# A change to a kernel

A Trainium2 kernel in raw Bass for eight cores. Each change is traced through the code before it is run; then its result is given, and at the end why.

## The inputs

From the reference program:

~~~python
kernel_name = 'mk_adj_resnorm_d2_adj_r2_3b35c4'
~~~

The reference program's inputs, by name, type and shape, before any split over the cores:

~~~text
x: float32 [8192, 128]
adj: float32 [8192, 8192]
L0_gnn_W: float32 [128, 128]
L1_gnn_W: float32 [128, 256]
L1_gnn_b: float32 [128]
~~~

## The kernel

This version passes the check below. Parts that the changes do not touch are left out, as marked.

~~~python
from contextlib import ExitStack
import numpy as np
import concourse.bass as bass
from concourse import mybir
F32 = mybir.dt.float32
I32 = mybir.dt.int32
U32 = mybir.dt.uint32
BF16 = mybir.dt.bfloat16
ALU = mybir.AluOpType
ACT = mybir.ActivationFunctionType
X_AXIS = mybir.AxisListType.X
P = 128
CORES = 8
N = 8192
D = 128
NT = N // P
OWN = N // CORES
OWN_TILES = OWN // P
NEEDED_TILES = 13
TILES = OWN_TILES + NEEDED_TILES
BANK = 512
EXT = 2
FEAT = D + EXT
ROW_FEAT = FEAT + 1
BITS = 16
FOLDED = N // BITS
MASK_PARTS = 2
# ... lines 28 to 35 left out
EDGE_TILES = 5
TILE_SLOTS = 3
UNUSED = 8 * 128
COLUMN_BIAS = 127 * FOLDED
TOP_BIT = -(1 << 23)
PAY = 5
LIST_PAY = 3
LIST_SLOTS = 3 * TOP
ROW_SLOTS = 3
PAIR = 2
UNITS = [(t, min(t + PAIR, TILES)) for t in range(0, TILES, PAIR)]
OWN_UNITS = OWN_TILES // PAIR
# ... lines 48 to 54 stand in the diff
LISTS = ((1, (OWN_TILES, OWN_TILES + 4)), (OWN_UNITS - 1, (OWN_TILES + 4, TILES)))
GROUP_ROOM = 8
# ... lines 57 to 66 stand in the diff
QUARTERS = 4
# ... lines 68 to 78 stand in the diff
DEN_EPS = 1e-10
CLIP = float(np.float32(1.0) - np.float32(EPS))
ATANH_CLIP = float(np.arctanh(np.float64(np.float32(CLIP))))
SERIES_BELOW = 0.25
# ... lines 83 to 85 left out
def build(nc, adj, adj_own, columns, own_columns, x, own_x, x_t, diag_in, w0, w1_t, bias, own_ids, out):
    with ExitStack() as ctx:
# ... lines 88 to 91 left out
        def sem(name):
            return ctx.enter_context(nc.semaphore(name))
        f0 = nc.dram_tensor("f0", (N, ROW_FEAT), F32, kind="Internal").ap()
        x1_all = nc.dram_tensor("x1_all", (N, D), F32, kind="Internal").ap()
# ... lines 96 to 101 stand in the diff
        x1_own = x_rows[:, 0:OWN_TILES]
        feats = shared[:, 0:NT * ROW_FEAT].rearrange("p (t f) -> p t f", f=ROW_FEAT)
        sums = sb("sums", [P, RING, ROW_FEAT])
        squares = sb("squares", [P, GROUP_ROOM, D])
        scratch = squares[:].rearrange("p t d -> p (t d)")
        words = sb("words", [P, TILES, FOUND])
        fixed = sb("fixed", [P, PAIR, FOUND], I32)
        span_base = sb("span_base", [P, PAIR, FOUND])
        group_1 = fixed[:].bitcast(F32)
        exponent = sb("exponent", [P, PAIR, FOUND], I32)
        top_bit = sb("top_bit", [P, PAIR, FOUND], I32)
        rest = sb("rest", [P, PAIR, FOUND])
# ... lines 114 to 146 left out
        diag = sb("diag", [P, NT])
# ... lines 148 to 167 left out
        before = sb("before", [P, P])
        fold_weights = sb("fold_weights", [P, BITS, P], BF16)
# ... lines 170 to 178 left out
        st0 = weighted[:].rearrange("p e r -> p (e r)")[:, 0:12 * NT].rearrange("p (c t) -> p c t", t=NT)
        scale = st0[:, 6]
        trouble = sb("trouble", [P, 5 + len(LISTS)])
        all_rest = scratch[:, 0:TILES * FOUND]
        all_top = onehots[:].rearrange("p s l -> p (s l)").bitcast(F32)[:, 0:TILES * FOUND]
# ... lines 184 to 189 left out
        no_weights = fold_weights[:, 0]
        p_fold = ps("p_fold", [P, 2 * BANK])
        p_h = ps("p_h", [P, OWN])
        p_pack = ps("p_pack", [P, BANK])
        p_late = ps("p_late", [P, 2 * BANK])
# ... lines 195 to 201 stand in the diff
        fold_weights_ready = sem("fold_weights_ready")
        weights_landed = sem("weights_landed")
        diag_landed = sem("diag_landed")
        linear_weights_landed = sem("linear_weights_landed")
        own_ids_landed = sem("own_ids_landed")
        x_cols_landed = [sem(f"x_cols_landed{q}") for q in range(QUARTERS)]
        mx_ready = sem("mx_ready")
        mx_copied = sem("mx_copied")
        x_squared = sem("x_squared")
        x_norms_added = sem("x_norms_added")
        mx_squared = sem("mx_squared")
        setup_norms_sq = sem("setup_norms_sq")
        setup_norms = sem("setup_norms")
        setup_ratio = sem("setup_ratio")
        setup_log = sem("setup_log")
        setup_angle = sem("setup_angle")
# ... lines 218 to 223 stand in the diff
        row_landed = [sem(f"row_landed{s}") for s in range(ROW_SLOTS)]
        mask_ready = sem("mask_ready")
        mask_folded = sem("mask_folded")
        words_found = sem("words_found")
        counts_ready = sem("counts_ready")
        prefix_ready = sem("prefix_ready")
# ... lines 230 to 252 left out
        dve_step = sem("dve_step")
# ... lines 254 to 301 left out
            def done(self, dve, instruction):
                self.n += 1
                instruction.then_inc(self.step, 1)
                dve.wait_ge(self.step, self.n)
        def wide(stat, width=D):
            return stat.unsqueeze(2).to_broadcast([P, stat.shape[1], width])
        def fused(result, a, scalar, b, op_a, op_b):
            return nc.vector.scalar_tensor_tensor(out=result, in0=a, scalar=scalar, in1=b, op0=op_a, op1=op_b)
        def artanh(dve, steps, c, ratio_out, ratio_sem):
            num, den = ratio_out
            steps.done(dve, nc.vector.tensor_scalar(den, c, -1.0, 1.0, ALU.mult, ALU.add))
            steps.done(dve, nc.vector.reciprocal(den, den))
            fused(num, c, 1.0, den, ALU.add, ALU.mult).then_inc(ratio_sem, 1)
        def artanh_series(dve, steps, c, t, result):
            steps.done(dve, nc.vector.tensor_tensor(t, c, c, ALU.mult))
            steps.done(dve, nc.vector.tensor_scalar(result, t, SERIES[0], None, ALU.mult))
            for coefficient in SERIES[1:]:
                steps.done(dve, fused(result, result, coefficient, t, ALU.add, ALU.mult))
            steps.done(dve, fused(result, result, 1.0, c, ALU.add, ALU.mult))
        def artanh_end(dve, steps, c, log, t2, result):
            steps.done(dve, fused(t2, log, -0.5, t2, ALU.mult, ALU.add))
            steps.done(dve, fused(t2, c, SERIES_BELOW, t2, ALU.is_lt, ALU.mult))
            steps.done(dve, fused(result, log, 0.5, t2, ALU.mult, ALU.add))
        def refine_root(dve, steps, square, root, t):
            steps.done(dve, nc.vector.reciprocal(t, root))
            steps.done(dve, fused(t, t, 0.5, square, ALU.mult, ALU.mult))
            steps.done(dve, fused(root, root, 0.5, t, ALU.mult, ALU.add))
        def moments(dve, steps, data, mean, var, var_sem):
# ... lines 330 to 340 left out
            nc.vector.tensor_scalar(var, var, 1.0 / D, EPS, ALU.mult, ALU.add).then_inc(var_sem, 1)
        def normalize(dve, steps, data, mean, var, std, t1, tile, factor=None):
# ... lines 343 to 346 left out
            for t in range(data.shape[1]):
                last = nc.vector.tensor_scalar(tile(t), data[:, t], mean[:, t:t + 1], t1[:, t:t + 1],
                                               ALU.subtract, ALU.mult)
            return last
        class Nodes:
            def __init__(self, sems, n, at, x):
                self.sems, self.n, self.tiles = sems, n, at.stop - at.start
# ... lines 354 to 361 left out
            def two_mean(self, dve, steps):
# ... lines 363 to 372 left out
                for k, (floor, op) in enumerate(((1.0, ALU.mult), (0.0, ALU.max))):
                    for t in range(self.tiles):
                        i = nc.vector.scalar_tensor_tensor(out=squares[:, t], in0=self.a[:, t], scalar=floor,
                                                           in1=self.a[:, t], op0=op, op1=ALU.mult,
                                                           accum_out=self.squared[:, k, t:t + 1])
# ... lines 378 to 383 left out
            def artanh_begin(self, dve, steps):
# ... lines 385 to 388 left out
                artanh(dve, steps, self.clipped, (self.log, self.s1), self.sems.ratio_ready)
# ... lines 390 to 404 left out
            def tanh_relu(self, act):
                act.wait_ge(self.sems.relu_norm, self.n)
                nc.scalar.activation(self.tanh, self.relu_norm, ACT.Tanh).then_inc(self.sems.relu_tanh, 1)
# ... lines 408 to 423 left out
        def half_tiles(h):
            return slice(h * OWN_TILES // HALVES, (h + 1) * OWN_TILES // HALVES)
        def store(engine, ready, h, stored):
            engine.wait_ge(ready, h + 1)
            tiles = half_tiles(h)
            engine.dma_start(out.rearrange("(t p) d -> p t d", p=P)[:, tiles], y_out[:, tiles]).then_inc(stored, 16)
# ... lines 430 to 432 left out
            k = t - OWN_TILES
            return (first_held[:, k] if k < FIRST_ROOM else last_held[:, k - FIRST_ROOM]), columns_landed[k], 16
        groups = [Nodes(sparse, n + 1, ring(a, b), x_rows[:, a:b]) for n, (a, b) in enumerate(GROUPS)]
# ... lines 436 to 441 stand in the diff
            return x_rows[:, t]
        def edge_tiles(u):
            a, b = UNITS[u]
            return EDGE_TILES if b - a == PAIR else TILE_SLOTS
        def gathers_of(u):
            a, b = UNITS[u]
# ... lines 448 to 455 left out
        def _(sp):
            sp.dma_start(ids[:, 0:OWN_TILES], own_ids).then_inc(own_ids_landed, 16)
            sp.dma_start(w0_sb[:], w0).then_inc(weights_landed, 16)
            sp.dma_start(diag[:], diag_in).then_inc(diag_landed, 16)
            for q in range(QUARTERS):
                part = slice(q * (N // QUARTERS), (q + 1) * (N // QUARTERS))
                sp.dma_start(x_cols[:, part], x_t[:, part]).then_inc(x_cols_landed[q], 16)
            def load_row(t):
                if t >= ROW_SLOTS:
                    sp.wait_ge(mask_ready, MASK_PARTS * (t - ROW_SLOTS + 1))
                sp.dma_start(rows[:, t % ROW_SLOTS], adj_own[t * P:(t + 1) * P])\
                    .then_inc(own_row_landed[t % ROW_SLOTS], 16)
            for t in range(EARLY_LOADS):
                load_row(t)
            sp.dma_start(x_rows[:, 0:OWN_TILES], own_x.rearrange("(t p) d -> p t d", p=P)).then_inc(own_x_landed, 16)
            sp.dma_start(w1_sb[:], w1_t.rearrange("(c p) o -> p c o", p=P)).then_inc(linear_weights_landed, 16)
            sp.dma_start(bias_sb[:], bias).then_inc(linear_weights_landed, 16)
# ... lines 473 to 479 stand in the diff
                load_row(t)
# ... lines 481 to 486 stand in the diff
            sp.wait_ge(y_stored, 16 * HALVES)
        @block.gpsimd
        def _(pool):
            def load_row(t):
                if t >= ROW_SLOTS:
                    pool.wait_ge(mask_ready, MASK_PARTS * (t - ROW_SLOTS + 1))
                gather(pool, rows[:, t % ROW_SLOTS], adj, ids[:, t:t + 1], row_landed[t % ROW_SLOTS])
# ... lines 494 to 518 left out
            def load_columns(t):
                to, landed, _ = columns_of(t)
                last = TILES - 1 - (TILES - 1 - (t >= OWN_TILES + FIRST_ROOM)) % ROW_SLOTS
                pool.wait_ge(mask_ready, MASK_PARTS * (last + 1))
# ... lines 523 to 527 left out
            for to, pattern, step in ((iota_all, [[1, PAIR * P]], 0), (lane, [[1, 1]], 1), (span_index, [[1, SPAN]], 0)):
                nc.gpsimd.iota(to[:], pattern=pattern, base=0, channel_multiplier=step,
                               allow_small_or_imprecise_dtypes=True).then_inc(consts_ready, 1)
            nc.gpsimd.iota(span_base[:], pattern=[[0, PAIR], [SPAN, SPANS], [0, TOP]], base=1, channel_multiplier=0,
                           allow_small_or_imprecise_dtypes=True).then_inc(consts_ready, 1)
            nc.gpsimd.iota(pos_base[:], pattern=[[ROOM, PAIR], [1, SLOTS]], base=UNUSED, channel_multiplier=0,
                           allow_small_or_imprecise_dtypes=True).then_inc(consts_ready, 1)
            nc.gpsimd.iota(row_base[:], pattern=[[0, len(UNITS)], [P, PAIR]], base=1, channel_multiplier=1,
                           allow_small_or_imprecise_dtypes=True).then_inc(consts_ready, 1)
            pool.wait_ge(ident_zeroed, 2)
            nc.gpsimd.affine_select(out=ident[:], in_=ident[:], compare_op=ALU.not_equal, fill=1.0, base=0,
# ... lines 539 to 544 stand in the diff
                    if part == 0:
                        pool.wait_ge(feats_stored, 16 * QUARTERS)
                    load_edges(part // 2, part % 2)
                    parts = part + 1
                for n, (_, (first, _)) in enumerate(LISTS):
# ... lines 550 to 552 left out
            for part in range(parts, 2 * len(UNITS) - 4):
                load_edges(part // 2, part % 2)
# ... lines 555 to 562 left out
            def general_nodes():
                pool.dma_start(feats, f0.rearrange("(t p) f -> p t f", p=P)).then_inc(g_feats_landed, 16)
# ... lines 565 to 568 left out
                with pool.Fori(0, NT):
# ... lines 570 to 575 left out
                    nc.gpsimd.tensor_tensor(all_ids[:], all_ids[:], step_ids[:], ALU.add).then_inc(g_ids_moved, 1)
# ... lines 577 to 587 left out
            def general_columns():
                nc.gpsimd.tensor_copy(all_ids[:], lane[:]).then_inc(g_ids_ready, 1)
                pool.wait_ge(g_ids_ready, 3)
                with pool.Fori(0, NT):
# ... lines 592 to 594 left out
                    nc.gpsimd.tensor_tensor(all_ids[:], all_ids[:], step_ids[:], ALU.add).then_inc(g_ids_moved, 1)
# ... lines 596 to 620 left out
        def _(pe):
            def features(c):
                if c % (CHUNKS // QUARTERS) == 0:
                    pe.wait_ge(x_cols_landed[c // (CHUNKS // QUARTERS)], 16)
                if c >= len(banks):
                    pe.wait_ge(mx_copied, c - len(banks) + 1)
                for t in range(CHUNK_TILES):
                    mm = pe.matmul(banks[c % len(banks)][:, t * D:(t + 1) * D],
                                   x_cols[:, c * BANK + t * P:c * BANK + (t + 1) * P], w0_sb[:],
                                   start=True, stop=True)
                mm.then_inc(mx_ready, 1)
            def x_norms(c):
                pe.wait_ge(x_squared, c + 1)
                for t in range(CHUNK_TILES):
                    at = c * CHUNK_TILES + t
                    mm = pe.matmul(p_norms[:, at:at + 1], x_sq[:, c % 2, t * P:(t + 1) * P], ones[:, 0:1],
                                   start=True, stop=True)
                mm.then_inc(x_norms_added, 1)
            def fold_part(t, part):
                folded = fold_banks[t % 2][:, 0:FOLDED]
                if part == 0:
                    if t > 1:
                        pe.wait_ge(words_found, t - 1)
                    pe.matmul(folded.rearrange("p (s i) -> p s i", i=SPAN), index_weight[:],
# ... lines 645 to 651 stand in the diff
                for part in range(MASK_PARTS):
                    fold_part(t, part)
            def prefix(u):
                a, b = UNITS[u]
                pe.wait_ge(counts_ready, u + 1)
                pe.matmul(p_pack[:, 0:b - a], before[:], count[:, a:b], start=True, stop=True).then_inc(prefix_ready, 1)
            def pack(u):
                a, b = UNITS[u]
                slots = SLOTS * (b - a)
                for s in range(slots):
                    if s % SLOTS == 0:
                        pe.wait_ge(onehots_ready, a + s // SLOTS + 1)
                    mm = pe.matmul(p_pack[:, PAIR:PAIR + EDGE_TILES * PAY], packed_onehot[:, s],
                                   payload[:, s].rearrange("p e c -> p (e c)"), start=s == 0, stop=s == slots - 1)
                mm.then_inc(edges_packed, 1)
            def add_flags(u):
                n = next(n for n, (last, _) in enumerate(LISTS) if u <= last)
                first = LISTS[n - 1][0] + 1 if n else 0
                pe.wait_ge(flags_onehots_ready, u + 1)
                for e in range(EDGE_TILES):
                    mm = pe.matmul(p_flags[:, n * NT:(n + 1) * NT], flag_lo[:, e], flag_hi[:, e],
                                   start=u == first and e == 0, stop=u == LISTS[n][0] and e == EDGE_TILES - 1)
                mm.then_inc(flags_added, 1)
# ... lines 675 to 678 left out
            def pack_list(n):
                a, b = LISTS[n][1]
                pe.wait_ge(list_onehots_ready, n + 1)
                for s in range(LIST_SLOTS):
                    mm = pe.matmul(p_list[:, 1:1 + LIST_PAY * (b - a)].rearrange("p (a b) -> p a b", a=LIST_PAY),
                                   onehots[:, s], list_pay[:, :, s, 0:b - a], start=s == 0, stop=s == LIST_SLOTS - 1)
                mm.then_inc(list_packed, 1)
            def add_edges(u):
# ... lines 687 to 690 left out
                for k in range(b - a):
                    for e in range(TILE_SLOTS):
                        mm = pe.matmul(p_sums[:, k * FEAT:(k + 1) * FEAT], weighted[:, k * TILE_SLOTS + e],
                                       edge_feat[:, u % EDGE_UNITS, 2 * k + e, 0:FEAT],
                                       start=e == 0, stop=e == TILE_SLOTS - 1)
                mm.then_inc(sums_ready, 1)
# ... lines 697 to 710 left out
            def turn_own(ready):
                pe.wait_ge(x1_ready, 1)
                for t in range(OWN_TILES):
                    mm = pe.transpose(p_late[:, t * P:(t + 1) * P], x1_own[:, t], ident[:])
                mm.then_inc(ready, 1)
# ... lines 716 to 723 left out
            def linear_sums(sems, h):
                pe.wait_ge(sems.h_copied, h + 1)
                for t in range(OWN_TILES)[half_tiles(h)]:
                    mm = pe.matmul(p_late[:, t * D:(t + 1) * D], h_t[:, t * P:(t + 1) * P], w1_sb[:, 1],
                                   start=False, stop=(t + 1) % (OWN_TILES // HALVES) == 0)
                mm.then_inc(sems.linear_ready, 1)
            pe.wait_ge(weights_landed, 16)
            pe.wait_ge(consts_ready, CONSTS)
            for c in range(CHUNKS):
                features(c)
                if c:
# ... lines 735 to 765 stand in the diff
            for v in SUMMED_LAST[:-1]:
                add_edges(v)
            pe.wait_ge(linear_weights_landed, 32)
# ... lines 769 to 773 left out
            for h in range(HALVES):
                for t in range(*GROUPS[-1]):
                    if h and t == GROUPS[-1][0] + BETWEEN:
                        linear_sums(sparse_linear, h - 1)
                    mm = add_half(t, h)
                mm.then_inc(sparse_linear.h_ready, 1)
# ... lines 780 to 783 left out
            def general_nodes():
                pe.wait_ge(g_feats_landed, 16)
                with pe.Fori(0, NT):
                    pe.wait_ge(g_row_landed, 16)
                    for c in range(CHUNKS):
                        for k in range(CHUNK_TILES):
                            at = (c * CHUNK_TILES + k) * P
                            mm = pe.transpose(fold_banks[c % 2][:, k * P:(k + 1) * P], rows[:, 0, at:at + P], ident[:])
                        mm.then_inc(g_turned, 1)
                        pe.wait_ge(g_turned_copied, c + 1)
                        for k in range(CHUNK_TILES):
                            mm = pe.matmul(p_sums[:, 0:FEAT], turned[:, c % 2, k * P:(k + 1) * P],
                                           feats[:, c * CHUNK_TILES + k, 0:FEAT], start=c == 0 and k == 0,
                                           stop=c == CHUNKS - 1 and k == CHUNK_TILES - 1)
                    mm.then_inc(g_sums_ready, 1)
# ... lines 799 to 829 left out
        def _(act):
            def mask_row(t, part):
                span = slice(part * N // MASK_PARTS, (part + 1) * N // MASK_PARTS)
                if part == 0:
                    if t < OWN_TILES:
# ... lines 835 to 843 stand in the diff
                    act.wait_ge(x_cols_landed[c // (CHUNKS // QUARTERS)], 16)
                if c >= 2:
                    act.wait_ge(x_norms_added, c - 1)
# ... lines 847 to 849 left out
                act.wait_ge(x_squared, c + 1)
                nc.scalar.activation(feats[:, c * CHUNK_TILES:(c + 1) * CHUNK_TILES, 0:D],
                                     banks[c % len(banks)].rearrange("p (t d) -> p t d", d=D), ACT.Copy)\
# ... lines 853 to 864 stand in the diff
            def scale_features(c):
                for t in range(c * CHUNK_TILES, (c + 1) * CHUNK_TILES):
                    i = nc.scalar.activation(feats[:, t, 0:D], feats[:, t, 0:D], ACT.Copy, scale=scale[:, t:t + 1])
                i.then_inc(act_scaled, 1)
            stages = [lambda g: g.root_norms(act), lambda g: g.log_ratio(act), lambda g: g.tanh_relu(act),
                      lambda g: g.root_var(act)]
            def stages_at(place):
                for n, first in enumerate(begin):
# ... lines 873 to 878 stand in the diff
                    scale_features(c)
            def copy_x1t(sems):
                act.wait_ge(sems.x1t_ready, 1)
                nc.scalar.activation(x1_t, p_late[:], ACT.Copy).then_inc(sems.x1t_copied, 1)
            for u in range((begin[-1] + STAGES - 1 + ACT_BEHIND) // PLACES + 1):
                for k in range(PAIR):
                    t = u * PAIR + k
                    for part in range(MASK_PARTS):
                        if EARLY_MASKS <= t < TILES:
                            mask_row(t, part)
                        if t == TILES - 1 and part == MASK_PARTS - 1:
                            act.wait_ge(mask_ready, MASK_PARTS * (t + 1))
                            copy_x1t(sparse_linear)
                        stages_at(PLACES * u + MASK_PARTS * k + part)
            def last_steps(sems):
                for h in range(HALVES):
                    act.wait_ge(sems.h_ready, h + 1)
                    part = slice(h * BANK, (h + 1) * BANK)
                    nc.scalar.activation(h_t[:, part], p_h[:, part], ACT.Copy).then_inc(sems.h_copied, 1)
# ... lines 898 to 908 left out
            def general_nodes():
                with act.Fori(0, NT):
# ... lines 911 to 914 left out
                    nc.scalar.activation(sums[:, 0, 0:FEAT], p_sums[:, 0:FEAT], ACT.Copy).then_inc(g_sums_copied, 1)
# ... lines 916 to 929 left out
        def _(dve):
# ... lines 931 to 938 left out
            v.tensor_copy(row_pay[:, :, 0], row_base[:, 0:TILES])
            v.tensor_scalar(row_key[:, 0:OWN_TILES], ids[:, 0:OWN_TILES], float(COLUMN_BIAS + 1), None, ALU.add)
# ... lines 941 to 944 left out
            done(v.tensor_tensor(from_own[:], iota[:, 0:NT], row_pay[:, 0:1, 1].to_broadcast([P, NT]), ALU.subtract))
            done(fused(others[:], from_own[:], float(OWN_TILES - 1), from_own[:], ALU.subtract, ALU.mult))
            done(v.tensor_scalar(others[:], others[:], 0.0, None, ALU.is_gt))
            def find(t):
                dve.wait_ge(mask_folded, MASK_PARTS * (t + 1))
# ... lines 950 to 1004 stand in the diff
                word = words[:, a:b]
                dve.wait_ge(words_found, b)
                done(v.tensor_scalar(fixed[:, 0:T], word, float(INDEX), None, ALU.mult))
                done(v.tensor_scalar(fixed[:, 0:T], fixed[:, 0:T], SPAN - 1, None, ALU.bitwise_and))
                v.tensor_tensor(group_1[:, 0:T], fixed[:, 0:T], span_base[:, 0:T], ALU.add)
                v.tensor_scalar(exponent[:, 0:T], word.bitcast(I32), 23, None, ALU.logical_shift_right)
                done(v.tensor_scalar(top_bit[:, 0:T], word.bitcast(I32), TOP_BIT, None, ALU.bitwise_and))
                done(v.tensor_tensor(rest[:, 0:T], word, top_bit[:, 0:T].bitcast(F32), ALU.subtract))
                fused(candidates[:, 0:T, 0:FOUND], exponent[:, 0:T], float(FOLDED), group_1[:, 0:T], ALU.mult, ALU.add)
                done(v.tensor_scalar(top_bit[:, 0:T], rest[:, 0:T].bitcast(I32), 23, None, ALU.logical_shift_right))
                done(fused(candidates[:, 0:T, FOUND:], top_bit[:, 0:T], float(FOLDED), group_1[:, 0:T],
                           ALU.mult, ALU.add))
                for k in range(T):
                    i = fused(candidates[:, k], candidates[:, k], row_key[:, a + k:a + k + 1], candidates[:, k],
                              ALU.not_equal, ALU.mult)
                done(i)
                for k in range(T):
                    i = v.max(best[:, a + k, 0:TOP], candidates[:, k])
                done(i)
                for k in range(T):
                    i = v.match_replace(candidates[:, k], best[:, a + k, 0:TOP], candidates[:, k], 0.0)
                done(i)
                for k in range(T):
                    i = v.max(best[:, a + k, TOP:], candidates[:, k])
                done(i)
                done(v.tensor_scalar(cols[:, 0:T], best[:, a:b, 0:SLOTS], float(COLUMN_BIAS), 0.0,
                                     ALU.subtract, ALU.max))
                done(v.tensor_scalar(used[:, 0:T], cols[:, 0:T], 1.0, None, ALU.min))
                v.tensor_reduce(count[:, a:b], used[:, 0:T], X_AXIS, ALU.add).then_inc(counts_ready, 1)
            def pack(u):
                a, b = UNITS[u]
                T = b - a
                S = T * SLOTS
                vals = packed_vals[:, 0:S].rearrange("p (t s) c -> p t s c", s=SLOTS)
                done(fused(pos[:, 0:T], used[:, 0:T], -float(UNUSED), pos_base[:, 0:T], ALU.mult, ALU.add))
                v.tensor_copy(vals[:, :, :, 2:PAY], row_pay[:, a:b].unsqueeze(2).to_broadcast([P, T, SLOTS, PAY - 2]))
                done(v.tensor_copy(vals[:, :, :, 0], cols[:, 0:T]))
                done(v.tensor_tensor(vals[:, :, :, 1], cols[:, 0:T], vals[:, :, :, 0], ALU.subtract))
                dve.wait_ge(prefix_ready, u + 1)
                first = p_pack[:, 0:T]
                v.tensor_tensor(ends[:, a:b], first, count[:, a:b], ALU.add)
                done(v.tensor_tensor(pos[:, 0:T], pos[:, 0:T], wide(first, SLOTS), ALU.add))
                for k in range(T):
                    i = fused(over[:, k], pos[:, k], float(ROOM * (k + 1)), pos[:, k], ALU.is_ge, ALU.mult)
                done(i)
                done(v.tensor_tensor(pos_i[:, 0:T], over[:, 0:T], pos[:, 0:T], ALU.add))
                positions = pos_i[:, 0:T].rearrange("p t s -> p (t s)")
                v.tensor_scalar(slot_i[:, 0:S], positions, 7, None, ALU.logical_shift_right)
                done(v.tensor_scalar(lane_i[:, 0:S], positions, P - 1, None, ALU.bitwise_and))
                done(v.tensor_tensor(slot_hot[:, 0:S], wide(slot_i[:, 0:S], EDGE_TILES),
                                     iota[:, 0:EDGE_TILES].unsqueeze(1).to_broadcast([P, S, EDGE_TILES]), ALU.is_equal))
                done(v.tensor_tensor(payload[:, 0:S], slot_hot[:, 0:S].unsqueeze(3).to_broadcast([P, S, EDGE_TILES, PAY]),
                                     packed_vals[:, 0:S].unsqueeze(2).to_broadcast([P, S, EDGE_TILES, PAY]), ALU.mult))
                for k in range(T):
                    some = slice(k * SLOTS, (k + 1) * SLOTS)
                    v.tensor_tensor(packed_onehot[:, some], wide(lane_i[:, some], P),
                                    iota[:].unsqueeze(1).to_broadcast([P, SLOTS, P]), ALU.is_equal)\
                        .then_inc(onehots_ready, 1)
            def point(u):
                dve.wait_ge(edges_packed, u + 1)
                done(v.tensor_copy(edges[:, u].rearrange("p e c -> p (e c)"), p_pack[:, PAIR:PAIR + EDGE_TILES * PAY]))
                fused(node_i[:], edges[:, u, :, 3], float(P), edges[:, u, :, 4], ALU.mult, ALU.add)
                done(v.tensor_tensor(col_1[:], edges[:, u, :, 0], edges[:, u, :, 1], ALU.add))
                v.tensor_scalar(edges[:, u, :, 2], edges[:, u, :, 2], 1.0, None, ALU.subtract)
                v.tensor_scalar(node_i[:], node_i[:], N.bit_length() - 1, None, ALU.logical_shift_left)
                done(v.tensor_scalar(col_i[:, u], col_1[:], -1.0, 0.0, ALU.add, ALU.max))
                v.tensor_tensor(flat_i[:, u], node_i[:], col_i[:, u], ALU.bitwise_or).then_inc(edges_ready, 1)
                if u < OWN_UNITS:
                    if u:
                        dve.wait_ge(flags_added, u)
                    v.tensor_scalar(flag_lo_i[:, 0:EDGE_TILES], col_i[:, u], P - 1, None, ALU.bitwise_and)
                    done(v.tensor_scalar(flag_hi_i[:, 0:EDGE_TILES], col_i[:, u], 7, None, ALU.logical_shift_right))
                    v.tensor_tensor(flag_hi, wide(flag_hi_i[:, 0:EDGE_TILES], NT),
                                    iota[:, 0:NT].unsqueeze(1).to_broadcast([P, EDGE_TILES, NT]), ALU.is_equal)
                    v.tensor_tensor(flag_lo, wide(flag_lo_i[:, 0:EDGE_TILES], P),
                                    iota[:].unsqueeze(1).to_broadcast([P, EDGE_TILES, P]), ALU.is_equal)\
                        .then_inc(flags_onehots_ready, 1)
# ... lines 1082 to 1100 left out
            def list_needed(n):
                a, b = LISTS[n][1]
                T = b - a
                dve.wait_ge(flags_added, LISTS[n][0] + 1)
# ... lines 1105 to 1108 left out
                v.scalar_tensor_tensor(out=needed, in0=flags, scalar=1.0, in1=others[:], op0=ALU.min,
                                       op1=ALU.mult, accum_out=needed_count[:, n:n + 1]).then_inc(needed_counted, 1)
# ... lines 1111 to 1136 left out
                if b < TILES:
                    done(v.tensor_scalar(listed_pos, listed_pos, -1.0, list_end[:], ALU.mult, ALU.add))
                    done(fused(left[:], listed_pos, float(T * P), needed, ALU.is_ge, ALU.mult))
# ... lines 1140 to 1142 left out
                tiles = slice(a - OWN_TILES, b - OWN_TILES)
                done(v.tensor_copy(list_out[:, :, tiles],
                                   p_list[:, 1:1 + LIST_PAY * T].rearrange("p (a b) -> p a b", a=LIST_PAY)))
                done(v.tensor_tensor(list_out[:, 1, tiles], list_out[:, 1, tiles], list_out[:, 0, tiles], ALU.subtract))
                v.tensor_copy(row_pay[:, a:b, 1], list_out[:, 1, tiles])
                v.tensor_copy(row_pay[:, a:b, 2], list_out[:, 2, tiles])
                i = fused(ids[:, a:b], list_out[:, 1, tiles], float(P), list_out[:, 2, tiles], ALU.mult, ALU.add)
# ... lines 1150 to 1155 stand in the diff
                i = groups[n].new_rows(dve, steps, lambda t: x1_tile(a + t), holds)
                i.then_inc(x1_ready, 1)
            def sums_there(n):
                dve.wait_ge(sums_added, (GROUPS[n][1] - 1) // PAIR + 1)
# ... lines 1160 to 1166 left out
            def stages_at(place):
                for n, first in enumerate(begin):
                    if 0 <= place - first < len(stages):
                        stages[place - first](n)
            def find_troubles():
# ... lines 1172 to 1179 left out
                a, b = LISTS[-1][1]
                v.tensor_scalar(trouble[:, 3:4], list_end[:], float((b - a) * P), None, ALU.is_gt)
                v.tensor_scalar(trouble[:, 5:], needed_count[:], float(LIST_SLOTS), None, ALU.is_gt)
                v.tensor_scalar(trouble[:, 1:2], trouble[:, 1:2], float(COLUMN_BIAS), None, ALU.is_gt)
                v.tensor_scalar(trouble[:, 2:3], trouble[:, 2:3], float(ROOM), None, ALU.is_gt)
                done(v.tensor_reduce(trouble[:, 4:5], all_rest, X_AXIS, ALU.max))
# ... lines 1186 to 1213 stand in the diff
                weight(w)
                finish_sums(w)
                if w == LAST_UNIT - 1:
                    stages_at(PLACES * len(UNITS))
# ... lines 1218 to 1220 left out
            def last_steps(sems):
                for h in range(HALVES):
                    tiles = half_tiles(h)
                    mean, var, std, t1 = (st[:, c, tiles] for c in (16, 17, 18, 19))
# ... lines 1225 to 1227 left out
                    moments(dve, steps, linear[:, tiles], mean, var, sems.var_ready)
# ... lines 1229 to 1233 left out
            v.tensor_scalar(overflow[:], p_pack[0:1, 0:1], 1.0, None, ALU.min).then_inc(overflow_ready, 1)
# ... lines 1235 to 1259 left out
def kernel(x, adj, L0_gnn_W, L1_gnn_W, L1_gnn_b):
# ... lines 1261 to 1263 left out
    shared = {
# ... lines 1265 to 1273 left out
    for core in range(CORES):
# ... lines 1275 to 1292 left out
~~~

## The check

Each version is built for the chip and then run in the instruction-level simulator with its race detector on. The run must end, and the outputs must be finite and agree with the reference within bounds. A version can fail by a data race, a semaphore race, a deadlock, NaN or inf, wrong values, a read of memory that it has not written, or a refusal by the build. The simulator fills memory that was never written with NaN and refuses most reads of bytes that still belong to an earlier tile.

## Change 1, to the kernel above

~~~diff
--- before.py
+++ after.py
@@ -48,7 +48,7 @@
 EDGE_UNITS = 4
 STAGES = 5
 PLACES = 4
-ACT_BEHIND = 3
+ACT_BEHIND = 6
 RING = 16
 FIRST_ROOM = 8
 GROUPS = ((0, 8), (8, 16), (16, 21))
@@ -57,10 +57,10 @@
 LAST_UNIT = len(UNITS) - 1
 OWN_COLUMNS_AFTER = [MASK_PARTS * (TILES - ROW_SLOTS) + k for k in (0, 0, 1, 2, 3, 4, 5, 6)]
 ROWS_AHEAD = 2
-PARTS_BEFORE_ROW = {12: 4, 13: 6, 14: 8, 15: 10, 16: 11, 17: 13, 18: 14, 19: 15, 20: 16}
-SUMMED_IN = {5: (0,), 6: (1, 2), 7: (3,), 8: (4, 5), 9: (6, 7)}
+PARTS_BEFORE_ROW = {11: 2, 12: 3, 13: 5, 14: 7, 15: 8, 16: 10, 17: 12, 19: 14}
+SUMMED_IN = {5: (0, 1), 6: (2, 3), 7: (4, 5), 8: (6,), 9: (7,)}
 SUMMED_LAST = (8, 9, 10)
-BEGIN = (4 * 8, 4 * 10)
+BEGIN = (4 * 7, 4 * 9)
 BETWEEN = 1
 HALVES = 2
 LIST_TILES = max(b - a for _, (a, b) in LISTS)
@@ -68,11 +68,14 @@
 CHUNK_TILES = BANK // D
 CHUNKS = NT // CHUNK_TILES
 SCALE_SHARES = 4
-EARLY_MASKS = 3
-EARLY_LOADS = 6
-FOLDED_AFTER = {9: 0, 10: 1}
-MASKED_AFTER = {8: (0, 0), 9: (0, 1), 12: (1, 0), 13: (1, 1)}
-FOUND_AFTER = 12
+POOL_SHARES = 2
+EARLY_MASKS = 4
+EARLY_LOADS = 7
+FOLDED_AFTER = {8: (0, 0), 9: (0, 1), 12: (1, 0), 13: (1, 1)}
+MASKED_AFTER = {7: (0, 0), 8: (0, 1), 11: (1, 0), 12: (1, 1)}
+FOUND_AFTER = {10: 0, 13: 1}
+DECODED_AFTER = 14
+TWO_MASKS_FROM = OWN_TILES + 1
 EPS = 1e-5
 MIN_NORM = 1e-15
 MIN_NORM_SQ = MIN_NORM * MIN_NORM
@@ -96,6 +99,7 @@
         rows = sb("rows", [P, ROW_SLOTS, N])
         mask = sb("mask", [P, N], BF16)
         shared = sb("shared", [P, max(OWN_TILES * OWN, NT * ROW_FEAT)])
+        late_mask = shared[:, N // 2:N].bitcast(BF16)
         own_held = shared[:, 0:OWN_TILES * OWN].rearrange("p (t r) -> p t r", r=OWN)
         first_held, last_held = (rows[:, slot].rearrange("p (t r) -> p t r", r=OWN) for slot in (0, 1))
         x_rows = sb("x_rows", [P, TILES, D])
@@ -195,7 +199,7 @@
         p_flags, p_list = p_late[:, 0:BANK], p_late[:, BANK:]
         p_sums = ps("p_sums", [P, BANK])
         banks = [p_flags, p_list, p_sums[:]]
-        p_norms = p_pack[:, 0:NT]
+        p_norms = p_h[:, 0:NT]
         fold_banks = [p_fold[:, 0:BANK], p_fold[:, BANK:]]
         ident_zeroed = sem("ident_zeroed")
         consts_ready = sem("consts_ready")
@@ -218,6 +222,7 @@
         setup_tanh = sem("setup_tanh")
         scale_ready = sem("scale_ready")
         act_scaled = sem("act_scaled")
+        pool_scaled = sem("pool_scaled")
         dve_scaled = sem("dve_scaled")
         feats_stored = sem("feats_stored")
         own_row_landed = [sem(f"own_row_landed{s}") for s in range(ROW_SLOTS)]
@@ -436,6 +441,10 @@
         general = Nodes(dense, 1, slice(0, 1), x_rows[:, OWN_TILES:OWN_TILES + 1])
         general_x = x_rows[:, OWN_TILES]
         begin = BEGIN
+        def mask_of(t):
+            return late_mask if t >= TWO_MASKS_FROM and (t - TWO_MASKS_FROM) % 2 == 0 else mask[:]
+        def last_masked_there(t):
+            return t - 1 if t < TWO_MASKS_FROM else t - 2
         def group_of(t):
             return next(n for n, (_, b) in enumerate(GROUPS) if t < b)
         def x1_tile(t):
@@ -473,7 +482,8 @@
             f0_view = f0.rearrange("(p t) f -> p t f", p=P)
             for q in range(QUARTERS):
                 tiles = slice(q * (NT // QUARTERS), (q + 1) * (NT // QUARTERS))
-                sp.wait_ge(dve_scaled, (q + 1) * (CHUNKS // QUARTERS) * (SCALE_SHARES - 1) // SCALE_SHARES)
+                sp.wait_ge(pool_scaled, (q + 1) * (CHUNKS // QUARTERS) * POOL_SHARES // SCALE_SHARES)
+                sp.wait_ge(dve_scaled, (q + 1) * (CHUNKS // QUARTERS) * (SCALE_SHARES - POOL_SHARES - 1) // SCALE_SHARES)
                 sp.wait_ge(act_scaled, (q + 1) * (CHUNKS // QUARTERS) // SCALE_SHARES)
                 sp.dma_start(f0_view[:, tiles], feats[:, tiles]).then_inc(feats_stored, 16)
             for t in range(EARLY_LOADS, OWN_TILES):
@@ -481,6 +491,8 @@
             sp.wait_ge(feats_stored, 16 * QUARTERS)
             for t in range(OWN_TILES):
                 sp.wait_ge(mask_ready, OWN_COLUMNS_AFTER[t])
+                if t >= OWN_TILES // 2:
+                    sp.wait_ge(mask_folded, MASK_PARTS * (TILES - 1))
                 sp.dma_start(own_held[:, t], own_columns[t * P:(t + 1) * P]).then_inc(own_columns_landed, 16)
             for h in range(HALVES):
                 store(sp, sparse_linear.y_ready, h, y_stored)
@@ -539,6 +551,12 @@
                                     pattern=[[-1, P]], channel_multiplier=1).then_inc(consts_ready, 1)
             nc.gpsimd.affine_select(out=before[:], in_=before[:], compare_op=ALU.is_ge, fill=0.0, base=-1,
                                     pattern=[[1, P]], channel_multiplier=-1).then_inc(consts_ready, 1)
+            pool.wait_ge(scale_ready, 1)
+            for c in range(CHUNKS):
+                if c % SCALE_SHARES < POOL_SHARES:
+                    tiles = slice(c * CHUNK_TILES, (c + 1) * CHUNK_TILES)
+                    nc.gpsimd.tensor_tensor(feats[:, tiles, 0:D], feats[:, tiles, 0:D], wide(scale[:, tiles]), ALU.mult)\
+                        .then_inc(pool_scaled, 1)
             parts = 0
             for t in range(OWN_TILES, TILES):
                 for part in range(parts, PARTS_BEFORE_ROW.get(t, parts)):
@@ -645,7 +663,7 @@
                               span_index[:].unsqueeze(1).to_broadcast([1, SPANS, SPAN]), start=True, stop=False)
                 pe.wait_ge(mask_ready, MASK_PARTS * t + part + 1)
                 for b in range(part * BITS // MASK_PARTS, (part + 1) * BITS // MASK_PARTS):
-                    mm = pe.matmul(folded, fold_weights[:, b], mask[:, b * FOLDED:(b + 1) * FOLDED],
+                    mm = pe.matmul(folded, fold_weights[:, b], mask_of(t)[:, b * FOLDED:(b + 1) * FOLDED],
                                    start=False, stop=b == BITS - 1)
                 mm.then_inc(mask_folded, 1)
             def fold(t):
@@ -735,31 +753,36 @@
                     x_norms(c - 1)
                 if c in FOLDED_AFTER:
                     pe.wait_ge(fold_weights_ready, 1)
-                    fold_part(0, FOLDED_AFTER[c])
+                    fold_part(*FOLDED_AFTER[c])
             x_norms(CHUNKS - 1)
-            for t in range(1, EARLY_MASKS):
-                fold(t)
             pe.wait_ge(mx_copied, CHUNKS)
-            pe.wait_ge(setup_norms_sq, 1)
-            for u in range(len(UNITS)):
+            prefix(0)
+            fold(2)
+            pack(0)
+            add_flags(0)
+            fold(3)
+            for u in range(1, len(UNITS)):
                 lists = [n for n, (last, _) in enumerate(LISTS) if u == last]
-                summed, next_summed = SUMMED_IN.get(u, ()), SUMMED_IN.get(u + 1, ())
+                summed = SUMMED_IN.get(u, ())
+                later = UNITS[u + 1] if u < LAST_UNIT else (0, 0)
+                if u < LAST_UNIT:
+                    fold(later[0])
                 prefix(u)
-                for v in summed[1:]:
+                for v in summed[:1]:
                     add_edges(v)
+                if later[1] - later[0] == PAIR:
+                    fold_part(later[0] + 1, 0)
                 pack(u)
                 if u < OWN_UNITS:
                     add_flags(u)
                 for n in lists:
                     list_prefix(n)
-                if 0 < u < LAST_UNIT:
-                    fold(UNITS[u + 1][0])
+                if later[1] - later[0] == PAIR:
+                    fold_part(later[0] + 1, 1)
                 for n in lists:
                     pack_list(n)
-                for v in next_summed[:1]:
+                for v in summed[1:]:
                     add_edges(v)
-                if u + 1 < len(UNITS) and UNITS[u + 1][0] + 1 < UNITS[u + 1][1]:
-                    fold(UNITS[u + 1][0] + 1)
                 if u == LAST_UNIT - 1:
                     pe.wait_ge(ids_ready, len(LISTS))
                     turn_own(sparse_linear.x1t_ready)
@@ -835,9 +858,11 @@
                         act.wait_ge(own_row_landed[t % ROW_SLOTS], 16 * (t // ROW_SLOTS + 1))
                     else:
                         act.wait_ge(row_landed[t % ROW_SLOTS], 16 * ((t - OWN_TILES) // ROW_SLOTS + 1))
-                if t:
-                    act.wait_ge(mask_folded, MASK_PARTS * (t - 1) + part + 1)
-                nc.scalar.activation(mask[:, span], rows[:, t % ROW_SLOTS, span].bitcast(U32), ACT.Sign)\
+                if t == TWO_MASKS_FROM:
+                    act.wait_ge(feats_stored, 16 * QUARTERS)
+                elif t:
+                    act.wait_ge(mask_folded, MASK_PARTS * last_masked_there(t) + part + 1)
+                nc.scalar.activation(mask_of(t)[:, span], rows[:, t % ROW_SLOTS, span].bitcast(U32), ACT.Sign)\
                     .then_inc(mask_ready, 1)
             for c in range(CHUNKS):
                 if c % (CHUNKS // QUARTERS) == 0:
@@ -853,12 +878,13 @@
                     .then_inc(mx_copied, 1)
                 if c in MASKED_AFTER:
                     mask_row(*MASKED_AFTER[c])
+            mask_row(2, 0)
             act.wait_ge(setup_norms_sq, 1)
             nc.scalar.activation(st0[:, 8:10], st0[:, 0:2], ACT.Sqrt).then_inc(setup_norms, 1)
-            mask_row(2, 0)
+            mask_row(2, 1)
             act.wait_ge(setup_ratio, 1)
             nc.scalar.activation(st0[:, 2], st0[:, 2], ACT.Ln).then_inc(setup_log, 1)
-            mask_row(2, 1)
+            mask_row(3, 0)
             act.wait_ge(setup_angle, 1)
             nc.scalar.activation(st0[:, 10], st0[:, 2], ACT.Tanh).then_inc(setup_tanh, 1)
             nc.scalar.activation(st0[:, 11], st0[:, 2], ACT.Exp, scale=-2.0).then_inc(setup_tanh, 1)
@@ -873,6 +899,7 @@
                     stage = place - ACT_BEHIND - first
                     if 0 <= stage < len(stages):
                         stages[stage](groups[n])
+            mask_row(3, 1)
             act.wait_ge(scale_ready, 1)
             for c in range(CHUNKS):
                 if c % SCALE_SHARES == SCALE_SHARES - 1:
@@ -950,55 +977,6 @@
                 for s in range(SPANS):
                     i = v.max(words[:, t, s * TOP:(s + 1) * TOP], fold_banks[t % 2][:, s * SPAN:(s + 1) * SPAN])
                 i.then_inc(words_found, 1)
-            ratio, clipped, t1, t2, g1 = (st0[:, c] for c in (2, 3, 4, 5, 7))
-            for c in range(CHUNKS):
-                dve.wait_ge(mx_copied, c + 1)
-                if c >= 2:
-                    dve.wait_ge(mx_squared, c - 1)
-                for t in range(c * CHUNK_TILES, (c + 1) * CHUNK_TILES):
-                    i = v.scalar_tensor_tensor(out=squares[:, t % GROUP_ROOM], in0=feats[:, t, 0:D], scalar=1.0,
-                                               in1=feats[:, t, 0:D], op0=ALU.mult, op1=ALU.mult,
-                                               accum_out=st0[:, 1, t:t + 1])
-                i.then_inc(mx_squared, 1)
-                if c == FOUND_AFTER:
-                    find(0)
-            x_norm, mx_norm, tanh, q = (st0[:, c] for c in range(8, 12))
-            dve.wait_ge(mx_squared, CHUNKS)
-            dve.wait_ge(x_norms_added, CHUNKS)
-            done(v.tensor_copy(st0[:, 0], p_norms))
-            v.tensor_scalar(st0[:, 0:2], st0[:, 0:2], MIN_NORM_SQ, None, ALU.max).then_inc(setup_norms_sq, 1)
-            dve.wait_ge(setup_norms_sq, 1)
-            dve.wait_ge(setup_norms, 1)
-            refine_root(dve, steps, st0[:, 0:2], st0[:, 8:10], st0[:, 2:4])
-            done(v.tensor_scalar(clipped, x_norm, CLIP, None, ALU.min))
-            artanh(dve, steps, clipped, (ratio, t1), setup_ratio)
-            artanh_series(dve, steps, clipped, st0[:, 10], t2)
-            done(v.reciprocal(g1, x_norm))
-            done(v.tensor_tensor(g1, g1, mx_norm, ALU.mult))
-            dve.wait_ge(setup_log, 1)
-            artanh_end(dve, steps, clipped, ratio, t2, ratio)
-            v.tensor_tensor(ratio, ratio, g1, ALU.mult).then_inc(setup_angle, 1)
-            done(v.reciprocal(scale, mx_norm))
-            dve.wait_ge(diag_landed, 16)
-            v.tensor_copy(feats[:, :, FEAT], diag[:])
-            done(v.memset(feats[:, :, D + 1], 1.0))
-            dve.wait_ge(setup_tanh, 2)
-            done(v.tensor_tensor(scale, scale, tanh, ALU.mult))
-            done(v.tensor_scalar(t1, q, 1.0, None, ALU.add))
-            done(v.reciprocal(t1, t1))
-            done(fused(q, q, 4.0, t1, ALU.mult, ALU.mult))
-            done(v.tensor_tensor(q, q, t1, ALU.mult))
-            gamma = t2
-            done(v.tensor_scalar(q, q, EPS, None, ALU.max))
-            done(v.reciprocal(gamma, q))
-            done(v.tensor_scalar(feats[:, :, D], gamma, 2.0, -1.0, ALU.mult, ALU.add))
-            fused(scale, gamma, 2.0, scale, ALU.mult, ALU.mult).then_inc(scale_ready, 1)
-            dve.wait_ge(scale_ready, 1)
-            for c in range(CHUNKS):
-                if c % SCALE_SHARES != SCALE_SHARES - 1:
-                    tiles = slice(c * CHUNK_TILES, (c + 1) * CHUNK_TILES)
-                    v.tensor_tensor(feats[:, tiles, 0:D], feats[:, tiles, 0:D], wide(scale[:, tiles]), ALU.mult)\
-                        .then_inc(dve_scaled, 1)
             def decode(u):
                 a, b = UNITS[u]
                 T = b - a
@@ -1150,6 +1128,61 @@
                 i.then_inc(ids_ready, 1)
                 dve.wait_ge(ids_ready, n + 1)
                 v.tensor_scalar(row_key[:, a:b], ids[:, a:b], float(COLUMN_BIAS + 1), None, ALU.add)
+            ratio, clipped, t1, t2, g1 = (st0[:, c] for c in (2, 3, 4, 5, 7))
+            for c in range(CHUNKS):
+                dve.wait_ge(mx_copied, c + 1)
+                if c >= 2:
+                    dve.wait_ge(mx_squared, c - 1)
+                for t in range(c * CHUNK_TILES, (c + 1) * CHUNK_TILES):
+                    i = v.scalar_tensor_tensor(out=squares[:, t % GROUP_ROOM], in0=feats[:, t, 0:D], scalar=1.0,
+                                               in1=feats[:, t, 0:D], op0=ALU.mult, op1=ALU.mult,
+                                               accum_out=st0[:, 1, t:t + 1])
+                i.then_inc(mx_squared, 1)
+                if c in FOUND_AFTER:
+                    find(FOUND_AFTER[c])
+                if c == DECODED_AFTER:
+                    decode(0)
+            x_norm, mx_norm, tanh, q = (st0[:, c] for c in range(8, 12))
+            dve.wait_ge(mx_squared, CHUNKS)
+            dve.wait_ge(x_norms_added, CHUNKS)
+            done(v.tensor_copy(st0[:, 0], p_norms))
+            v.tensor_scalar(st0[:, 0:2], st0[:, 0:2], MIN_NORM_SQ, None, ALU.max).then_inc(setup_norms_sq, 1)
+            dve.wait_ge(setup_norms_sq, 1)
+            pack(0)
+            dve.wait_ge(setup_norms, 1)
+            refine_root(dve, steps, st0[:, 0:2], st0[:, 8:10], st0[:, 2:4])
+            done(v.tensor_scalar(clipped, x_norm, CLIP, None, ALU.min))
+            artanh(dve, steps, clipped, (ratio, t1), setup_ratio)
+            artanh_series(dve, steps, clipped, st0[:, 10], t2)
+            done(v.reciprocal(g1, x_norm))
+            done(v.tensor_tensor(g1, g1, mx_norm, ALU.mult))
+            point(0)
+            find(2)
+            dve.wait_ge(setup_log, 1)
+            artanh_end(dve, steps, clipped, ratio, t2, ratio)
+            v.tensor_tensor(ratio, ratio, g1, ALU.mult).then_inc(setup_angle, 1)
+            done(v.reciprocal(scale, mx_norm))
+            dve.wait_ge(diag_landed, 16)
+            v.tensor_copy(feats[:, :, FEAT], diag[:])
+            done(v.memset(feats[:, :, D + 1], 1.0))
+            find(3)
+            dve.wait_ge(setup_tanh, 2)
+            done(v.tensor_tensor(scale, scale, tanh, ALU.mult))
+            done(v.tensor_scalar(t1, q, 1.0, None, ALU.add))
+            done(v.reciprocal(t1, t1))
+            done(fused(q, q, 4.0, t1, ALU.mult, ALU.mult))
+            done(v.tensor_tensor(q, q, t1, ALU.mult))
+            gamma = t2
+            done(v.tensor_scalar(q, q, EPS, None, ALU.max))
+            done(v.reciprocal(gamma, q))
+            done(v.tensor_scalar(feats[:, :, D], gamma, 2.0, -1.0, ALU.mult, ALU.add))
+            fused(scale, gamma, 2.0, scale, ALU.mult, ALU.mult).then_inc(scale_ready, 1)
+            dve.wait_ge(scale_ready, 1)
+            for c in range(CHUNKS):
+                if POOL_SHARES <= c % SCALE_SHARES < SCALE_SHARES - 1:
+                    tiles = slice(c * CHUNK_TILES, (c + 1) * CHUNK_TILES)
+                    v.tensor_tensor(feats[:, tiles, 0:D], feats[:, tiles, 0:D], wide(scale[:, tiles]), ALU.mult)\
+                        .then_inc(dve_scaled, 1)
             def new_rows(n):
                 a, b = GROUPS[n]
                 holds = list_out[:, 0, a - OWN_TILES:b - OWN_TILES] if a >= OWN_TILES else None
@@ -1186,28 +1219,31 @@
                 v.tensor_scalar(trouble[:, 0:1], trouble[:, 0:1], 1.0, None, ALU.is_ge)
                 done(v.tensor_scalar(trouble[:, 4:5], trouble[:, 4:5], 1.0, None, ALU.is_ge))
                 v.tensor_reduce(troubles[:], trouble[:], X_AXIS, ALU.max).then_inc(troubles_ready, 1)
-            for u in range(len(UNITS)):
+            decode(1)
+            for u in range(1, len(UNITS)):
                 summed = SUMMED_IN.get(u, ())
-                if u:
-                    find(UNITS[u][0])
+                later = UNITS[u + 1] if u < LAST_UNIT else (0, 0)
+                if u > 1:
+                    decode(u)
                 for w in summed[:1]:
                     weight(w)
-                stages_at(PLACES * u)
-                for t in range(UNITS[u][0] + 1, UNITS[u][1]):
-                    find(t)
-                decode(u)
+                if u < LAST_UNIT:
+                    find(later[0])
+                pack(u)
                 for w in summed[:1]:
                     finish_sums(w)
+                stages_at(PLACES * u)
+                point(u)
+                for n, (last, _) in enumerate(LISTS):
+                    if u == last:
+                        list_needed(n)
                 for w in summed[1:]:
                     weight(w)
                 stages_at(PLACES * u + 1)
-                pack(u)
-                point(u)
+                if later[1] - later[0] == PAIR:
+                    find(later[0] + 1)
                 for w in summed[1:]:
                     finish_sums(w)
-                for n, (last, _) in enumerate(LISTS):
-                    if u == last:
-                        list_needed(n)
                 stages_at(PLACES * u + 2)
                 stages_at(PLACES * u + 3)
             for w in SUMMED_LAST:
~~~

### Trace

1. The hunks, in order.
 - Constants: `ACT_BEHIND` 3 to 6; `PARTS_BEFORE_ROW`, `SUMMED_IN`, `BEGIN` = (28, 36).
 - `POOL_SHARES`, four early masks, seven early loads, and the tables for setup masks, folds, finds and decode.
 - `late_mask`, a view of `shared`. `p_norms` moves from `p_pack` to `p_h`. New semaphore `pool_scaled`. `mask_of`, `last_masked_there`.
 - SP: split scale waits, and a `mask_folded` wait before own columns 4..7.
 - Pool: scales half of the feature chunks.
 - PE: fold source, setup folds, new unit loop.
 - ACT: mask waits, and places of `mask_row(2..3)`.
 - DVE: setup block moved after the unit functions, with `find`, `decode(0)`, `pack(0)`, `point(0)` inside; new unit loop.

2. Sizes. TILES = 21, so there are 11 units, unit 10 = (20, 21), OWN_UNITS = 4. CHUNK_TILES = 4, CHUNKS = 16. The lists end at units 1 and 3.

3. `late_mask = shared[:, N // 2:N].bitcast(BF16)`: fp32 columns 4096..8191 give 8192 bf16 columns, as `mask` has. `shared` has at least 64*131 = 8384 columns. The view is in bounds and adds no space.

4. Does a mask overwrite one still being folded? t = 1..8 use `mask` and wait for tile t-1. t = 9 takes `late_mask`. t = 10 takes `mask`, last used by 8: `last_masked_there` gives 8, wait 17 for part 0. t = 11 waits for 9, t = 19 for 17, t = 20 for 18. PE folds in tile and part order, and matmuls complete in program order (the Trainium skill's TensorE page), so each count names the right fold.

5. `late_mask` overlays `feats`. At t = 9 ACT waits `feats_stored, 16 * QUARTERS` = 64, so all four stores have read it. SP issued them only after the scaling. Closed.

6. `own_held` tiles 4..7 occupy the same 4096..8191. SP waits `mask_folded, MASK_PARTS * (TILES - 1)` = 40, which is every fold through tile 19, the last user. Tiles 0..3 lie below 4096. Closed.

7. Scale counts. Per quarter of four chunks, Pool takes c%4 = 0, 1, DVE 2, ACT 3. SP waits 2(q+1), 1(q+1), 1(q+1), so the counts agree. The Pool operands are SBUF fp32, which GpSimd may access. Pool instructions touch disjoint tiles and read `scale` behind `scale_ready`, so the warning that Q7 cores are not ordered between Pool instructions has nothing to bite on. `scale` lies in `weighted`, which `weight(0)` rewrites at u = 5. Those Pool reads end before `pool_scaled` lets the stores go, and ACT's tile 9 mask, needed before u = 5, waits for the stores.

8. `p_norms` in `p_h`. DVE reads it after `x_norms_added` reaches 16. Meanwhile PE writes `p_pack`, another bank, so the dropped `setup_norms_sq` wait on PE is not missed. The next printed use of `p_h` is in the last steps.

9. `p_pack` itself. `prefix(u)` waits `counts_ready, u + 1`, raised by `decode(u)`. `decode(1)` follows `point(0)`, and in the loop `decode(u)` follows `point(u-1)`, the last read. PE's `pack(u)` waits `onehots_ready`, issued after the DVE read of `first` has been waited for. No collision.

10. Setup cycle? ACT makes mask (0,0) after chunk 7, (0,1) after 8, (1,0) after 11, (1,1) after 12. PE folds them after features 8, 9, 12, 13. Features(13) needs only 11 copies. Mask (1,0) needs fold 1. DVE's `find(1)` at c = 13 needs 4 folds, and PE waits there for no step of DVE's chunk loop. `decode(0)` at c = 14 has `words_found` = 2.

11. After the chunks PE runs `prefix(0)`, `fold(2)`, `pack(0)`, `add_flags(0)`, `fold(3)`. Mask (2,1) needs `setup_norms_sq`, which DVE raises before `pack(0)`. `point(0)` needs PE `pack(0)`, hence mask (2,1), not gated by `point`. ACT then takes Ln and mask (3,0) (fold 5 is in `fold(2)`), then waits `setup_angle`, which DVE reaches after `find(2)`. `find(3)` needs mask (3,1), and that stands before ACT's `scale_ready` wait. SP's `load_row(6)` waits `mask_ready` 8, reached by the same mask. No cycle.

12. Could `decode(0)`, `pack(0)` or `point(0)` write over live setup data (`st0` in `weighted`, `x_cols`, `x_sq`)? `fixed`, `words`, `exponent`, `rest` are own tensors. The placements of `candidates`, `payload`, `packed_onehot`, `flag_lo` are left out, so this stays an open risk.

13. Loop, u = 1. DVE: `find(4)`, `pack(1)`, `point(1)`, `list_needed(0)`, `find(5)`. PE: `fold(4)`, `prefix(1)`, `fold_part(5, 0)`, `pack(1)`, flags, `list_prefix(0)`, `fold_part(5, 1)`, `pack_list(0)`. `fold_part(5, 0)` needs `words_found` 4, already there. `find(5)` comes after `list_needed(0)` and PE's part 1 comes before `pack_list`: compatible.

14. u = 3 folds tiles 8 and 9, rows from list 0, issued at u = 1. Row 9's mask waits the feature stores, which need nothing from unit 3. Row 12 needs list 1 (u = 3) and is folded at u = 5.

15. Pool order against the edge ring of 4. The wait inside `load_edges` is left out; a reuse wait on unit u-4's sum is the demanding case. Unit 4 loads before row 16, which is folded at u = 7, and `add_edges(0)` is at u = 5. Unit 5 before row 17: `add_edges(1)` at u = 5. Unit 6 before row 19 (folded at u = 8): `add_edges(2)` and `point(6)` at u = 6. Unit 7 after row 20: `add_edges(3)` at u = 6, and `weight(7)` is at u = 9. No circle.

16. Sums on both sides, u = 5: DVE `weight(0)`, `find(12)`, `pack(5)`, `finish_sums(0)`, and later `weight(1)`, `find(13)`, `finish_sums(1)`. PE `fold(12)`, `prefix(5)`, `add_edges(0)`, `fold_part(13, 0)`, `pack(5)`, `fold_part(13, 1)`, `add_edges(1)`. Each DVE wait on PE has a producer not behind it.

17. Group stages. Group 0 begins at place 28 (u = 7); units 0..3 are summed by u = 6. DVE stage 1 at place 29 needs ACT's at place 34, after `mask_row(17, 0)`: it needs fold 31 (tile 15, u = 6) and row 17. Stage 3 at 31 needs ACT place 36, after mask (18,0), which needs tile 16's fold, first in PE's u = 7. Stage 4 at 32 needs ACT 37. Closed.

18. Group 1 begins at 36, after `finish_sums(7)`. Stage 1 at 37 needs ACT place 42, behind `copy_x1t` at tile 20. That needs PE `turn_own` at the end of u = 9, which needs `add_edges(7)`, `pack(9)` and `x1_ready` from place 32, all before DVE place 37. ACT's loop covers (36+4+6)//4+1 = 12 units, places to 47, and the last stage is at 45. Group 1 ends on DVE at place 40, so `stages_at(44)` does nothing. No stage is lost.

19. Weighing. The printed waits and counts all close. The riskiest new access is ACT writing `late_mask` over `feats`, closed by `act.wait_ge(feats_stored, 16 * QUARTERS)`, with its other end closed by the `mask_folded` 40 wait. What remains is the unseen aliasing of step 12 and the hidden waits of `load_edges`. The forecast is a pass, with a data race as the main residual risk.

Verdict before the run: it passes the check (chance of passing: 80 in 100).

### Result

The version passed the check. It also gave the right result on a Trainium2 chip.

## Why change 1 passed

A near version failed with a data race:

~~~text
PsumBankConflict: PSUM bank conflict (core 0): DVE READ(p_pack) and the earlier PE WRITE(p_pack) both use PSUM bank 4, partitions 0-31, and nothing orders them: the earlier instruction is PE instruction #163 and engine DVE is only synchronized with PE instructions through #162.
Prior Instruction I-1021 :  PE Matmult wait:S[counts_ready]>=1 out=[dt.float32@p_pack_set:[[512, 128], [1, 2]]] in=[dt.float32@count_set:[[21, 128], [1, 2]], dt.float32@before_set:[[128, 128], [1, 128]]] start_tensor_calc=True stop_tensor_calc=True tile_size=(128, 128) tile_position=(0, 0)  update:S[prefix_ready]++1
[cut]
~~~

From that version to this one:

~~~diff
--- before.py
+++ after.py
@@ -200,5 +200,5 @@
         p_sums = ps("p_sums", [P, BANK])
         banks = [p_flags, p_list, p_sums[:]]
-        p_norms = p_pack[:, NT:2 * NT]
+        p_norms = p_h[:, 0:NT]
         fold_banks = [p_fold[:, 0:BANK], p_fold[:, BANK:]]
         ident_zeroed = sem("ident_zeroed")
~~~

The easiest place to break was the setup norms. PE writes `p_norms` in `x_norms`, and DVE reads it with `done(v.tensor_copy(st0[:, 0], p_norms))`. The kernel before the change kept it in `p_pack` and held PE by `pe.wait_ge(setup_norms_sq, 1)` before the first prefix. The change drops that wait. PE now runs `prefix(0)` straight after `pe.wait_ge(mx_copied, CHUNKS)`. Its own wait, `counts_ready` at 1, is met by `decode(0)`, which DVE issues at c = 14, before the norms are copied.

The line that keeps this right is `p_norms = p_h[:, 0:NT]`: the DVE read and the prefix write fall in different banks. The near version had `p_norms = p_pack[:, NT:2 * NT]`, with columns disjoint from the prefix output but in the same bank. Its message names exactly that prefix matmul (`wait:S[counts_ready]>=1`, `update:S[prefix_ready]++1`). It has DVE synchronized only through PE #162, while the write is #163. The DVE instruction itself is cut off, but the printed code leaves only the `tensor_copy`: it waits for the `x_norms` matmuls, which PE issues just before the prefix, while DVE's next read of `p_pack`, in `pack(0)`, waits for `prefix_ready`.

The deciding rule is in the Trainium skill's PSUM page and the message agrees: accesses by two engines must be ordered per bank and quadrant, not per address.

The trace in hindsight. The forecast was right. Step 8 decided it: it named the dropped `setup_norms_sq` wait and closed it by the separate bank. Step 9 adds that later prefixes are held by `point(u-1)`.



Step 19 ranks the `late_mask` access as riskiest, while the near run shows the bank move carried the case. Step 12's aliasing rested on left-out lines, as did the edge-ring wait of step 15; the pass on the simulator and the correct chip result show no failure from either. Step 10's claim about PE waits leaves `fold_weights_ready` without a printed producer, and steps 17 and 18 rely on a DVE stage list that is not printed.

To carry over. When a reordering drops a cross-engine wait, find every PSUM tensor that it guarded and check that the newly overlapping accesses of the two engines lie in different banks or quadrants, or are still ordered in another way; disjoint columns of one bank and quadrant are not enough.
